# A change to a kernel

A Trainium2 kernel in raw Bass. Each change is traced through the code before it is run; then its result is given, and at the end why.

## The inputs

From the reference program:

~~~python
kernel_name = 'mk_dlrm_tower_d1_rec_r8_d4c152'
~~~

The reference program's inputs, by name, type and shape:

~~~text
dense_ctx: float32 [2048, 16]
ids: int32 [2048, 39]
tbl_0: float32 [1000, 32]
tbl_1: float32 [12500, 32]
tbl_2: float32 [1250, 32]
tbl_3: float32 [1250, 32]
tbl_4: float32 [1000, 32]
tbl_5: float32 [12500, 32]
tbl_6: float32 [1250, 32]
tbl_7: float32 [125000, 32]
tbl_8: float32 [1000, 32]
tbl_9: float32 [1000, 32]
tbl_10: float32 [125000, 32]
tbl_11: float32 [12500, 32]
tbl_12: float32 [125000, 32]
tbl_13: float32 [1250, 32]
tbl_14: float32 [125000, 32]
tbl_15: float32 [1250, 32]
tbl_16: float32 [1000, 32]
tbl_17: float32 [125000, 32]
tbl_18: float32 [1000, 32]
tbl_19: float32 [12500, 32]
tbl_20: float32 [1000, 32]
tbl_21: float32 [1250, 32]
tbl_22: float32 [12500, 32]
tbl_23: float32 [1250, 32]
tbl_24: float32 [1250, 32]
tbl_25: float32 [1250, 32]
tbl_26: float32 [125000, 32]
tbl_27: float32 [1250, 32]
tbl_28: float32 [1250, 32]
tbl_29: float32 [125000, 32]
tbl_30: float32 [1000, 32]
tbl_31: float32 [1000, 32]
tbl_32: float32 [1250, 32]
tbl_33: float32 [12500, 32]
tbl_34: float32 [1250, 32]
tbl_35: float32 [1000, 32]
tbl_36: float32 [1000, 32]
tbl_37: float32 [1000, 32]
tbl_38: float32 [1000, 32]
W_top1: float32 [208, 512]
b_top1: float32 [512]
W_top2: float32 [512, 256]
b_top2: float32 [256]
W_top3: float32 [256, 1]
L0_rec_W1: float32 [1521, 128]
L0_rec_W2: float32 [2496, 128]
~~~

## The kernel

This version passes the check below. Parts that the changes do not touch are left out, as marked.

~~~python
from contextlib import ExitStack
import concourse.bass as bass
from concourse import mybir
F32 = mybir.dt.float32
BF16 = mybir.dt.bfloat16
I32 = mybir.dt.int32
ALU = mybir.AluOpType
ACT = mybir.ActivationFunctionType
FIELDS = 39
DIM = 32
BATCH = 2048
TILE = 128
GROUPS = 4
BLOCKS = TILE // GROUPS
ROUNDS = BATCH // (2 * TILE)
QUARTERS = 4
QCOLS = TILE * DIM // QUARTERS
QBLOCKS = BLOCKS // QUARTERS
HALF = QCOLS // 2
HID = 64
FIN2 = 128
COPIES = 3
ROWS = COPIES * FIELDS
SHIFTS = (FIELDS + 1) // 2
CHUNKS = -(-SHIFTS // COPIES)
LAST_ROWS = (SHIFTS - COPIES * (CHUNKS - 1)) * FIELDS
HALF_F = (FIELDS + 1) // 2
# ... lines 28 to 40 stand in the diff
Y_LAST = AUX_END - QUARTERS
class Count:
    def __init__(self, start, n=0):
        self.start, self.n = start, n
    def next(self):
        self.n += 1
        return self.n
    def value(self, n=None):
        return self.start + (self.n if n is None else n)
def aux_start(i):
# ... lines 51 to 58 stand in the diff
    with ctx:
        def sb(name, shape, dt=F32):
            return ctx.enter_context(nc.sbuf_tensor(name, shape, dt))
        def pb(name, shape, dt=F32):
            return ctx.enter_context(nc.psum_tensor(name, shape, dt))
# ... lines 64 to 70 stand in the diff
        wt1_z2 = sb("wt1_z2", [128, TOP1])
        wt1_ctx = sb("wt1_ctx", [CTX, TOP1])
        wt2 = sb("wt2", [128, M1, TOP2])
        wt3 = sb("wt3", [128, M2])
        bias1 = sb("bias1", [128, M1])
        bias2 = sb("bias2", [128, M2])
        select = sb("select", [ROWS, 1 + CHUNKS, 128], BF16)
        eye_bf = sb("eye_bf", [128, 128], BF16)
        eye_f = sb("eye_f", [128, 128])
        ids_sb = [sb(f"ids_sb{p}", [TILE, FIELDS], I32) for p in range(2)]
        x_rows = [sb(f"x_rows{p}", [TILE, FIELDS * DIM]) for p in range(2)]
        x_gd = [sb(f"x_gd{p}", [128, PADDED, BLOCKS]) for p in range(2)]
        x_rest = sb("x_rest", [128, BLOCKS, FIELDS])
# ... lines 84 to 90 stand in the diff
        gram_h = sb("gram_h", [128, HALF_F, PAIR])
        gram_x = sb("gram_x", [128, HALF_F, PAIR])
        z1 = sb("z1", [128, PAIR])
        z2 = sb("z2", [128, PAIR])
        ctx_t = sb("ctx_t", [CTX, PAIR])
        top1 = sb("top1", [128, M1, PAIR])
        top2 = sb("top2", [128, M2, PAIR])
        y_sb = sb("y_sb", [1, PAIR])
        selected_ps = [pb(f"selected_ps{s}", [128, QCOLS]) for s in range(2)]
        hidden_ps = [pb(f"hidden_ps{q}", [128, HALF]) for q in range(2)]
        aux_ps = [pb(f"aux_ps{n}", [128, HALF]) for n in range(2)]
        gathers_begun = sem("gathers_begun")
        consts = sem("consts_loaded")
        casts = sem("casts_loaded")
        ids_loaded = [sem(f"ids_loaded{p}") for p in range(2)]
        gathered = [sem(f"gathered{p}") for p in range(2)]
        ctx_loaded = sem("ctx_loaded")
        cleared = sem("buffers_cleared")
        weights_ready = sem("pair_weights_summed")
        x_turned = sem("x_turned")
        high_ready = sem("high_part_ready")
        rest_ready = sem("rest_ready")
        mid_ready = sem("mid_part_ready")
        parts_ready = sem("x_parts_ready")
# ... lines 115 to 120 stand in the diff
        aux_ready = sem("aux_ready")
        aux_copied = sem("aux_copied")
# ... lines 123 to 129 stand in the diff
            (wt3[:], w_top3), (bias1[:], b_top1), (bias2[:], b_top2),
        ]
        CASTS = [(select[:], selection), (eye_bf[:], ident)]
        block = ctx.enter_context(nc.Block())
        @block.sync
        def _(sp):
            def load_ids(i, p):
                sp.dma_start(ids_sb[p][:], ids[bass.ds((2 * i + p) * TILE, TILE), :])\
                  .then_inc(ids_loaded[p], 16)
            def load_ctx(i):
                sp.dma_start(ctx_t[:], dense_t[:, bass.ds(i * PAIR, PAIR)]).then_inc(ctx_loaded, 16)
            def store_y(i):
                last = isinstance(i, int) and i == ROUNDS
                sp.wait_ge(aux_copied, aux_start(i) + (Y_LAST if last else Y_COPY))
# ... lines 144 to 162 stand in the diff
            def gather(i, p, first):
                if not first:
                    pool.wait_ge(x_turned, 2 * i + p - 1)
                pool.wait_ge(ids_loaded[p], 16 * (i + 1))
                pool.sem_inc(gathers_begun, 1)
                for f in range(FIELDS):
                    pool.indirect_dma_start(
                        out=x_rows[p][:, f * DIM:(f + 1) * DIM], out_offset=None,
                        in_=tables[f], in_offset=bass.IndirectOffsetOnAxis(ap=ids_sb[p][:, f:f + 1], axis=0),
                    ).then_inc(gathered[p], 16)
            for dst, src in CASTS:
                pool.dma_start(dst, src).then_inc(casts, 16)
            for p in range(2):
                gather(0, p, True)
            with pool.Fori(1, ROUNDS) as i:
                for p in range(2):
                    gather(i, p, False)
        @block.vector
        def _(dve):
            def turn(i, p):
                dve.wait_ge(gathered[p], 16 * FIELDS * (i + 1))
                nc.vector.transpose(x_gd[p][:, 0:FIELDS, :].rearrange("p f l -> p (f l)"),
                                    x_rows[p][:]).then_inc(x_turned, 1)
            def rest(t, p):
                dve.wait_ge(high_ready, t + 1)
                nc.vector.tensor_tensor(x_rest[:], x_gd[p][:, 0:FIELDS, :].rearrange("p f l -> p l f"),
                                        x_parts[:, :, 0, :], ALU.subtract).then_inc(rest_ready, 1)
            def low(t):
                dve.wait_ge(mid_ready, t + 1)
# ... lines 192 to 236 stand in the diff
            round_(0, first=True)
            with dve.Fori(1, ROUNDS - 1) as i:
                round_(i)
            round_(ROUNDS - 1, last=True)
        @block.scalar
        def _(act):
            def copy(out, in_):
                return nc.scalar.activation(out, in_, ACT.Copy)
            def high(t, p):
                act.wait_ge(x_turned, t + 1)
                copy(x_parts[:, :, 0, :], x_gd[p][:, 0:FIELDS, :].rearrange("p f l -> p l f"))\
                    .then_inc(high_ready, 1)
            def mid(t):
                act.wait_ge(rest_ready, t + 1)
                copy(x_parts[:, :, 1, :], x_rest[:]).then_inc(mid_ready, 1)
            def spread_x(p, part):
                if part == 0:
                    copy(hx[:, :, HID:HID + FIELDS], x_gd[p][:, 0:FIELDS, :].rearrange("p f l -> p l f"))
                    return
                rows = slice(DIM * (part - 1), DIM * part)
                last = copy(x_diag[rows, :, :, part - 1, :],
# ... lines 258 to 266 stand in the diff
            def aux(counts, work):
                n = counts.next()
                act.wait_ge(aux_ready, counts.value())
                work(aux_ps[(n - 1) % 2]).then_inc(aux_copied, 1)
            def x_turn(counts, p, q):
                aux(counts, lambda bank: copy(x_cols[p][:, q, :], bank[:].bitcast(BF16)[0:ROWS, :]))
            def hidden_turn(counts, q):
                out = hx[:, q * QBLOCKS:(q + 1) * QBLOCKS, 0:HID].rearrange("p (c m) k -> p m c k", c=2)
                aux(counts, lambda bank: copy(out, bank[:].rearrange("p (m c k) -> p m c k", c=2, k=HID)))
            def grams(counts, p, q, b):
                n = GRAM_BATCHES[b]
                l0 = q * QBLOCKS + sum(GRAM_BATCHES[:b])
                def work(bank):
                    view = bank[:, 0:n * GCOLS].rearrange("p (l a g f) -> p a l g f", a=2, g=GROUPS, f=HALF_F)
                    for to, rows in ((gram_h, 0), (gram_x, HID)):
                        cols = to[:, :, TILE * p:TILE * (p + 1)].rearrange("p f (g l) -> p l g f", g=GROUPS)
                        for a in range(2):
                            last = copy(cols[HID * a:HID * (a + 1), l0:l0 + n, :, :],
                                        view[rows:rows + HID, a, :, :, :])
                    return last
                aux(counts, work)
            def round_end(counts, step, i):
                def relu(out, bank, m0, bias, ms):
                    for k in range(ms):
                        last = nc.scalar.activation(out[:, m0 + k, :], bank[:, k * PAIR:(k + 1) * PAIR],
                                                    ACT.Relu, bias=bias[:, m0 + k:m0 + k + 1])
                    return last
                if step == "z":
                    aux(counts, lambda bank: copy(z2[:], bank[:, 0:PAIR]))
                    aux(counts, lambda bank: copy(z1[:], bank[:, 0:PAIR]))
                elif step == "top1":
                    aux(counts, lambda bank: relu(top1, bank, 0, bias1, 2))
                    aux(counts, lambda bank: relu(top1, bank, 2, bias1, 2))
                elif step == "top2":
                    aux(counts, lambda bank: relu(top2, bank, 0, bias2, 2))
                else:
                    act.wait_ge(y_free, i)
                    aux(counts, lambda bank: copy(y_sb[:], bank[0:1, 0:PAIR]))
            def quarter_end(counts, p, q):
                hidden_turn(counts, q)
# ... lines 307 to 362 stand in the diff
            high(0, 0)
            mid(0)
            aux_n = Count(0)
# ... lines 366 to 372 stand in the diff
            aux_n = round_(ROUNDS - 1, last=True)
            take_hidden(2 * QUARTERS * CHUNKS * ROUNDS, QUARTERS - 1)
            quarter_end(aux_n, 1, QUARTERS - 1)
            for step in ("z", "top1", "top2", "y"):
                round_end(aux_n, step, ROUNDS)
        @block.tensor
        def _(pe):
            def aux(counts, work, needs=None):
                n = counts.next()
                least = n - 2 if needs is None else max(n - 2, needs)
                if not isinstance(counts.start, int) or counts.start + least > 0:
                    pe.wait_ge(aux_copied, counts.value(least))
                work(aux_ps[(n - 1) % 2]).then_inc(aux_ready, 1)
                return n
            def x_turn(counts, t, p, q):
                if q == 0:
                    pe.wait_ge(parts_ready, t + 1)
                def work(bank):
                    for m in range(QBLOCKS):
                        last = nc.tensor.transpose(
                            bank[:].bitcast(BF16)[0:ROWS, m * 128:(m + 1) * 128],
                            x_parts[:, q * QBLOCKS + m, :, :].rearrange("p c f -> p (c f)"), eye_bf[:])
                    return last
                aux(counts, work)
            def hidden_turn(counts, n_copied, q):
                pe.wait_ge(hidden_copied, n_copied)
                def work(bank):
                    for m in range(HALF // 128):
                        cols = slice(m * 128, (m + 1) * 128)
                        last = nc.tensor.transpose(bank[:, cols], hidden[q % 2][:, cols], eye_f[:])
                    return last
                return aux(counts, work)
            def grams(counts, turned, n_spread, q, b):
                if b == 0:
                    pe.wait_ge(spread, n_spread)
                l0 = q * QBLOCKS + sum(GRAM_BATCHES[:b])
                def work(bank):
                    for m in range(GRAM_BATCHES[b]):
                        last = nc.tensor.matmul(
                            bank[:, m * GCOLS:(m + 1) * GCOLS], hx[:, l0 + m, :],
                            x_diag[:, l0 + m, :, :, :].rearrange("p a g f -> p (a g f)"),
                            start=True, stop=True)
                    return last
                return aux(counts, work, turned)
            def z_step(counts, needs):
                def second(bank):
                    for f in range(HALF_F):
                        last = nc.tensor.matmul(bank[:, 0:PAIR], w_second[:, f, :], gram_h[:, f, :],
                                                start=f == 0, stop=f == HALF_F - 1)
                    return last
                def first_(bank):
                    for f in range(HALF_F):
                        half = f % 2
                        last = nc.tensor.matmul(bank[HID * half:HID * (half + 1), 0:PAIR],
                                                w_final[:, f, :], gram_x[:, f, :],
                                                start=f < 2, stop=f >= HALF_F - 2)
                    return last
                aux(counts, second, needs)
                return aux(counts, first_, needs)
            def top1_step(counts, needs, i):
                pe.wait_ge(ctx_loaded, 16 * i)
                for h in range(2):
                    def work(bank):
                        for k in range(2):
                            cols = slice((2 * h + k) * 128, (2 * h + k + 1) * 128)
                            out = bank[:, k * PAIR:(k + 1) * PAIR]
                            nc.tensor.matmul(out, wt1_z1[:, cols], z1[:], start=True, stop=False)
                            nc.tensor.matmul(out, wt1_z2[:, cols], z2[:], start=False, stop=False)
                            last = nc.tensor.matmul(out, wt1_ctx[:, cols], ctx_t[:], start=False, stop=True)
                        return last
                    n = aux(counts, work, needs)
                return n
            def top2_step(counts, needs):
                def work(bank):
                    for k in range(M2):
                        out = bank[:, k * PAIR:(k + 1) * PAIR]
                        for m in range(M1):
                            last = nc.tensor.matmul(out, wt2[:, m, k * 128:(k + 1) * 128], top1[:, m, :],
                                                    start=m == 0, stop=m == M1 - 1)
                    return last
                return aux(counts, work, needs)
            def y_step(counts, needs):
                def work(bank):
                    for m in range(M2):
                        last = nc.tensor.matmul(bank[0:1, 0:PAIR], wt3[:, m:m + 1], top2[:, m, :],
# ... lines 458 to 534 stand in the diff
            pe.wait_ge(cleared, 4)
            pe.wait_ge(weights_ready, 1)
            aux_n = Count(0)
            for q in range(QUARTERS):
# ... lines 539 to 549 stand in the diff
            aux_n = round_(ROUNDS - 1, last=True)
            turned_n = hidden_turn(aux_n, 2 * QUARTERS * ROUNDS, QUARTERS - 1)
            for b in range(len(GRAM_BATCHES)):
                gram_n = grams(aux_n, turned_n, 2 * ROUNDS, QUARTERS - 1, b)
            z_n = z_step(aux_n, gram_n)
            top_n = top1_step(aux_n, z_n, ROUNDS)
            top_n = top2_step(aux_n, top_n)
            y_step(aux_n, top_n)
def build(nc, a, out):
    dlrm_tower(nc, a["dense_t"], a["ids"], [a[f"tbl_{f}"] for f in range(FIELDS)], a["w1_pairs"],
               a["w1_mirrored"], a["w1_final"], a["w2_pairs"], a["w_top1"], a["b_top1"], a["w_top2"],
               a["b_top2"], a["w_top3"], a["selection"], a["ident"], out)
def lay_out(inputs):
    import numpy as np
    w1 = np.asarray(inputs["L0_rec_W1"]).reshape(FIELDS, FIELDS, 2 * HID)
    w2 = np.asarray(inputs["L0_rec_W2"]).reshape(FIELDS, HID, FIN2)
    i = np.arange(FIELDS)
    pairs = np.zeros((COPIES, FIELDS, CHUNKS, HID), np.float32)
    mirrored = np.zeros((COPIES, FIELDS, CHUNKS, HID), np.float32)
    selection = np.zeros((COPIES, FIELDS, 1 + CHUNKS, 128), np.float32)
    for a in range(COPIES):
        selection[:, i, 0, a * FIELDS + i] = 1.0
        for c in range(CHUNKS):
            shift = COPIES * c + a
            if shift >= SHIFTS:
                continue
            j = (i + shift) % FIELDS
            pairs[a, :, c] = w1[i, j, :HID]
            if shift:
                mirrored[a, :, c] = w1[j, i, :HID]
            selection[:, j, 1 + c, a * FIELDS + i] = 1.0
    final = np.zeros((HALF_F, 2, HID, HID), np.float32)
    second = np.zeros((HALF_F, 2, HID, FIN2), np.float32)
    for f in range(FIELDS):
        final[f // 2, f % 2, :FIELDS] = w1[:, f, HID:]
        second[f // 2, f % 2] = w2[f]
    arrays = {
        "dense_t": np.asarray(inputs["dense_ctx"]).T,
        "ids": np.asarray(inputs["ids"]),
        "w1_pairs": pairs.reshape(ROWS, CHUNKS, HID),
        "w1_mirrored": mirrored.reshape(ROWS, CHUNKS, HID),
        "w1_final": final.transpose(1, 2, 0, 3).reshape(128, HALF_F, HID),
        "w2_pairs": second.transpose(1, 2, 0, 3).reshape(128, HALF_F, FIN2),
        "w_top1": np.asarray(inputs["W_top1"]),
        "b_top1": np.asarray(inputs["b_top1"]).reshape(M1, 128).T,
        "w_top2": np.asarray(inputs["W_top2"]),
        "b_top2": np.asarray(inputs["b_top2"]).reshape(M2, 128).T,
        "w_top3": np.asarray(inputs["W_top3"]).reshape(M2, 128).T,
        "selection": selection.reshape(ROWS, 1 + CHUNKS, 128),
        "ident": np.eye(128, dtype=np.float32),
    }
    for f in range(FIELDS):
# ... lines 602 to 615 left out
~~~

## The check

Each version is built for the chip and then run in the instruction-level simulator with its race detector on. The run must end, and the outputs must be finite and agree with the reference within bounds. A version can fail by a data race, a semaphore race, a deadlock, NaN or inf, wrong values, a read of memory that it has not written, or a refusal by the build. The simulator fills memory that was never written with NaN and refuses most reads of bytes that still belong to an earlier tile.

## Change 1, to the kernel above

~~~diff
--- before.py
+++ after.py
@@ -28,13 +28,19 @@
 PADDED = 2 * HALF_F
 GCOLS = 2 * GROUPS * HALF_F
 GRAM_BATCHES = (3, 3, 2)
-RING = 4
+SELECTED = 3
 TOP1, TOP2, CTX = 512, 256, 16
 M1, M2 = TOP1 // 128, TOP2 // 128
 PAIR = 2 * TILE
-A_AT = 5
-USES = CHUNKS + 1
-SPREAD_AT = {False: {0: (0, 1), 1: (2,), 2: (3,), 3: (4,)}, True: {0: (0, 1, 2, 3, 4)}}
+USES = SELECTED + 1
+BANK = {0: 0, 1: 1, 2: 0, "left": 1}
+SELECT_AFTER = {0: (2, 0), 1: ("left", 1), 3: (0, 1), 4: (1, 1)}
+PREPARE = {False: {"turn": (0, 0), "high": (0, 2), "rest": (0, 3), "mid": (0, 6), "low": (1, 1),
+                   "cols": {(2, 0): 0, (2, 1): 1, (3, 0): 2, (3, 1): 3}},
+           True: {"turn": (2, 3), "high": (2, 4), "rest": (2, 5), "mid": (2, 6), "low": (3, 0),
+                  "cols": {(3, 1): 0, (3, 2): 1, (3, 4): 2, (3, 6): 3}}}
+GRAM_AT = (4, 5, 6)
+SPREAD_AT = {False: {0: (0, 1), 1: (2, 3), 2: (4,)}, True: {0: (0, 1, 2, 3, 4)}}
 AUX_ROUND = 2 * (QUARTERS + QUARTERS * (1 + len(GRAM_BATCHES))) + 6
 AUX_END = 1 + len(GRAM_BATCHES) + 6
 Y_COPY = 2 * (1 + len(GRAM_BATCHES)) + 6
@@ -51,8 +57,8 @@
     return i * AUX_ROUND - (AUX_END - QUARTERS)
 def product_rows(chunk):
     return LAST_ROWS if chunk == CHUNKS - 1 else ROWS
-def uses_of_quarter():
-    return [*range(A_AT), "left", *range(A_AT, CHUNKS)]
+def is_shifted(chunk):
+    return chunk >= SELECTED
 def dlrm_tower(nc, dense_t, ids, tables, w1_pairs, w1_mirrored, w1_final, w2_pairs,
                w_top1, b_top1, w_top2, b_top2, w_top3, selection, ident, y):
     ctx = ExitStack()
@@ -64,7 +70,6 @@
         def sem(name):
             return ctx.enter_context(nc.semaphore(name))
         w_pair = sb("w_pair", [ROWS, CHUNKS, HID])
-        w_mirror = sb("w_mirror", [ROWS, CHUNKS, HID])
         w_final = sb("w_final", [128, HALF_F, HID])
         w_second = sb("w_second", [128, HALF_F, FIN2])
         wt1_z1 = sb("wt1_z1", [128, TOP1])
@@ -84,7 +89,8 @@
         x_parts = sb("x_parts", [128, BLOCKS, COPIES, FIELDS], BF16)
         x_cols = [sb(f"x_cols{p}", [ROWS, QUARTERS, QCOLS], BF16) for p in range(2)]
         left = [sb(f"left{q}", [ROWS, QCOLS]) for q in range(2)]
-        product = [sb(f"product{r}", [ROWS, QCOLS]) for r in range(RING)]
+        product = [sb(f"product{c}", [ROWS, QCOLS]) for c in range(CHUNKS)]
+        w_mirror = product[CHUNKS - 1][:, 0:CHUNKS * HID].rearrange("r (c k) -> r c k", k=HID)
         hidden = [sb(f"hidden{q}", [128, HALF]) for q in range(2)]
         hx = sb("hx", [128, BLOCKS, 2 * HID])
         x_diag = sb("x_diag", [128, BLOCKS, 2, GROUPS, HALF_F])
@@ -115,6 +121,7 @@
         spread = sem("x_spread")
         selected = sem("selected")
         left_copied = sem("left_copied")
+        shifted = {c: sem(f"chunk{c}_shifted") for c in range(CHUNKS) if is_shifted(c)}
         products = sem("products_ready")
         summed = sem("products_summed")
         hidden_copied = sem("hidden_copied")
@@ -123,7 +130,7 @@
         y_free = sem("y_free")
         y_stored = sem("y_stored")
         CONSTS = [
-            (w_pair[:], w1_pairs), (w_mirror[:], w1_mirrored), (eye_f[:], ident), (w_final[:], w1_final), (w_second[:], w2_pairs),
+            (w_pair[:], w1_pairs), (w_mirror, w1_mirrored), (eye_f[:], ident), (w_final[:], w1_final), (w_second[:], w2_pairs),
             (wt1_z1[0:HID, :], w_top1[0:HID, :]), (wt1_z1[HID:2 * HID, :], w_top1[0:HID, :]),
             (wt1_z2[:], w_top1[HID:HID + FIN2, :]), (wt1_ctx[:], w_top1[HID + FIN2:, :]),
             (wt2[:], w_top2.rearrange("(m p) n -> p m n", p=128)),
@@ -144,19 +151,42 @@
                 sp.dma_start(y[:, bass.ds((i - 1) * PAIR, PAIR)], y_sb[:]).then_inc(y_stored, 16)
                 sp.wait_ge(y_stored, 16 * i)
                 sp.sem_inc(y_free, 1)
-            def round_(i):
+            def next_ids(i):
                 for p in range(2):
                     sp.wait_ge(gathered[p], 16 * FIELDS * i)
                     load_ids(i, p)
-                store_y(i)
-                load_ctx(i)
+            def shift_right_factors(n_quarter, left_q):
+                for c in shifted:
+                    if c == SELECTED:
+                        sp.wait_ge(left_copied, n_quarter + 1)
+                    if isinstance(n_quarter, int) and n_quarter == 0:
+                        sp.wait_ge(weights_ready, 1)
+                    else:
+                        sp.wait_ge(summed, CHUNKS * n_quarter - CHUNKS + c + 1)
+                    copies = product_rows(c) // FIELDS
+                    for a in range(copies):
+                        shift = COPIES * c + a
+                        sp.dma_start(product[c][a * FIELDS:(a + 1) * FIELDS, :],
+                                     left[left_q][shift:shift + FIELDS, :]).then_inc(shifted[c], 16)
+            def round_(i, first=False, last=False):
+                for n in range(2 * QUARTERS):
+                    if n == 0 and not last:
+                        next_ids(i + 1)
+                    if n == 2 and not first:
+                        store_y(i)
+                        load_ctx(i)
+                    if not (last and n == 2 * QUARTERS - 1):
+                        shift_right_factors(2 * QUARTERS * i + n + 1, (n + 1) % 2)
             for p in range(2):
                 load_ids(0, p)
             for dst, src in CONSTS:
                 sp.dma_start(dst, src).then_inc(consts, 16)
             load_ctx(0)
-            with sp.Fori(1, ROUNDS) as i:
+            shift_right_factors(0, 0)
+            round_(0, first=True)
+            with sp.Fori(1, ROUNDS - 1) as i:
                 round_(i)
+            round_(ROUNDS - 1, last=True)
             store_y(ROUNDS)
         @block.gpsimd
         def _(pool):
@@ -192,45 +222,46 @@
                 nc.vector.tensor_tensor(x_parts[:, :, 2, :], x_rest[:], x_parts[:, :, 1, :],
                                         ALU.subtract).then_inc(parts_ready, 1)
             def round_(i, first=False, last=False):
-                sel = Count(2 * QUARTERS * USES * i + 1)
+                quarter = Count(2 * QUARTERS * i)
                 prod = Count(2 * QUARTERS * CHUNKS * i)
-                lefts = Count(2 * QUARTERS * i)
                 for p in range(2):
                     more = not (last and p == 1)
+                    first_tile = first and p == 0
                     i_next, p_next = (i, 1) if p == 0 else (i + 1, 0)
                     t_next = 2 * i + p + 1
+                    plan = PREPARE[first_tile]
                     for q in range(QUARTERS):
-                        lefts.next()
-                        for use in uses_of_quarter():
-                            sel.next()
-                            if use == "left":
-                                continue
-                            n = prod.next()
-                            rows = product_rows(use)
-                            if use == 0:
-                                dve.wait_ge(left_copied, lefts.value())
-                            skipped = int(not more and q == QUARTERS - 1 and use >= A_AT)
-                            dve.wait_ge(selected, sel.value() - skipped)
-                            if not first or n > RING:
-                                dve.wait_ge(summed, prod.value() - RING)
-                            nc.vector.tensor_tensor(
-                                product[(n - 1) % RING][0:rows, :], left[q % 2][0:rows, :],
-                                selected_ps[sel.n % 2][0:rows, :], ALU.mult).then_inc(products, 1)
-                            if more and (q, use) == (0, 0):
-                                if not (first and p == 0):
+                        for c in range(CHUNKS):
+                            rows = product_rows(c)
+                            if c == 0:
+                                dve.wait_ge(left_copied, quarter.value() + 1)
+                            if is_shifted(c):
+                                dve.wait_ge(shifted[c], (quarter.value() + 1) * (16 * rows // FIELDS))
+                                right = product[c][0:rows, :]
+                            else:
+                                dve.wait_ge(selected, quarter.value() * USES + c + 2)
+                                if not (first_tile and q == 0):
+                                    dve.wait_ge(summed, prod.value() + 1 - CHUNKS)
+                                right = selected_ps[c % 2][0:rows, :]
+                            prod.next()
+                            nc.vector.tensor_tensor(product[c][0:rows, :], left[q % 2][0:rows, :],
+                                                    right, ALU.mult).then_inc(products, 1)
+                            if more and (q, c) == plan["turn"]:
+                                if not first_tile:
                                     dve.wait_ge(spread, t_next - 1)
                                 turn(i_next, p_next)
-                            if more and (q, use) == (0, 4):
+                            if more and (q, c) == plan["rest"]:
                                 rest(t_next, p_next)
-                            if more and (q, use) == (1, 1):
+                            if more and (q, c) == plan["low"]:
                                 low(t_next)
+                        quarter.next()
             for p in range(2):
                 nc.vector.memset(x_gd[p][:, FIELDS:PADDED, :], 0.0).then_inc(cleared, 1)
             nc.vector.memset(hx[:, :, HID + FIELDS:2 * HID], 0.0).then_inc(cleared, 1)
             nc.vector.memset(x_diag[:].rearrange("p l a g f -> p (l a g f)"), 0.0).then_inc(cleared, 1)
             nc.vector.memset(y_sb[:], 0.0).then_inc(y_free, 1)
             dve.wait_ge(consts, 16 * len(CONSTS))
-            nc.vector.tensor_tensor(w_pair[:], w_pair[:], w_mirror[:], ALU.add).then_inc(weights_ready, 1)
+            nc.vector.tensor_tensor(w_pair[:], w_pair[:], w_mirror, ALU.add).then_inc(weights_ready, 1)
             turn(0, 0)
             rest(0, 0)
             low(0)
@@ -258,9 +289,9 @@
                             x_gd[p][rows, :, :].rearrange("p (f a) l -> p l a f", a=2))
                 if part == GROUPS:
                     last.then_inc(spread, 1)
-            def take_left(sel, q, ahead=1):
-                act.wait_ge(selected, sel.value(sel.n + ahead))
-                copy(left[q % 2][:], selected_ps[(sel.n + ahead) % 2][0:ROWS, :]).then_inc(left_copied, 1)
+            def take_left(n_quarter, q):
+                act.wait_ge(selected, n_quarter * USES + 1)
+                copy(left[q % 2][:], selected_ps[1][0:ROWS, :]).then_inc(left_copied, 1)
             def take_hidden(n_summed, q):
                 act.wait_ge(summed, n_summed)
                 copy(hidden[q % 2][:], hidden_ps[q % 2][:]).then_inc(hidden_copied, 1)
@@ -307,56 +338,44 @@
                 for b in range(len(GRAM_BATCHES)):
                     grams(counts, p, q, b)
             def round_(i, first=False, last=False):
-                sel = Count(2 * QUARTERS * USES * i + 1)
-                prod = Count(2 * QUARTERS * CHUNKS * i)
+                quarter = Count(2 * QUARTERS * i)
                 aux_n = Count(QUARTERS if first else aux_start(i))
                 for p in range(2):
                     more = not (last and p == 1)
-                    i_next, p_next = (i, 1) if p == 0 else (i + 1, 0)
+                    p_next = 1 - p
                     t = 2 * i + p
+                    plan = PREPARE[first and p == 0]
                     for q in range(QUARTERS):
                         before = (p, q - 1) if q else (1 - p, QUARTERS - 1)
                         has_before = not (first and (p, q) == (0, 0))
                         end_of_round = not first and (p, q) == (0, 1)
-                        for pos, use in enumerate(uses_of_quarter()):
-                            sel.next()
-                            if pos == 0:
-                                if has_before:
-                                    take_hidden(prod.value(), before[1])
+                        for c in range(CHUNKS):
+                            if c == 0 and has_before:
+                                take_hidden(quarter.value() * CHUNKS, before[1])
                             if q == 1:
-                                for part in SPREAD_AT[end_of_round].get(pos, ()):
+                                for part in SPREAD_AT[end_of_round].get(c, ()):
                                     spread_x(p, part)
-                            if pos == 0 and end_of_round:
+                            if c == 0 and end_of_round:
                                 round_end(aux_n, "z", i)
-                            if pos == 1 and q >= 2 and more:
-                                x_turn(aux_n, p_next, 2 * (q - 2))
-                            if pos == 2 and q >= 2 and more:
-                                x_turn(aux_n, p_next, 2 * (q - 2) + 1)
-                            if pos == 2 and q == 0 and more:
+                            if more and (q, c) in plan["cols"]:
+                                x_turn(aux_n, p_next, plan["cols"][q, c])
+                            if c == 2 and has_before:
+                                hidden_turn(aux_n, before[1])
+                            if c == 2 and (more or q < QUARTERS - 1):
+                                take_left(quarter.value() + 1, q + 1)
+                            if c == 2 and end_of_round:
+                                round_end(aux_n, "top1", i)
+                            if more and (q, c) == plan["high"]:
                                 high(t + 1, p_next)
-                            if pos == 3:
-                                if has_before:
-                                    hidden_turn(aux_n, before[1])
-                                if end_of_round:
-                                    round_end(aux_n, "top1", i)
-                            if pos == 4 and (more or q < QUARTERS - 1):
-                                take_left(sel, q + 1)
-                            if pos == 4 and has_before:
-                                grams(aux_n, *before, 0)
-                            if pos == 6:
-                                if has_before:
-                                    grams(aux_n, *before, 1)
-                                if end_of_round:
-                                    round_end(aux_n, "top2", i)
-                            if pos == 7:
-                                if q == 0 and more:
-                                    mid(t + 1)
-                                if has_before:
-                                    grams(aux_n, *before, 2)
-                                if end_of_round:
-                                    round_end(aux_n, "y", i)
-                            if use != "left":
-                                prod.next()
+                            if has_before and c in GRAM_AT:
+                                grams(aux_n, *before, GRAM_AT.index(c))
+                            if end_of_round and c == 5:
+                                round_end(aux_n, "top2", i)
+                            if end_of_round and c == 6:
+                                round_end(aux_n, "y", i)
+                            if more and (q, c) == plan["mid"]:
+                                mid(t + 1)
+                        quarter.next()
                 return aux_n
             act.wait_ge(cleared, 4)
             act.wait_ge(consts, 16 * len(CONSTS))
@@ -366,7 +385,7 @@
             for q in range(QUARTERS):
                 x_turn(aux_n, 0, q)
                 if q == 0:
-                    take_left(Count(1), 0, ahead=0)
+                    take_left(0, 0)
             round_(0, first=True)
             with act.Fori(1, ROUNDS - 1) as i:
                 round_(i)
@@ -458,77 +477,67 @@
                                                 start=m == 0, stop=m == M2 - 1)
                     return last
                 aux(counts, work, needs)
-            def select_into(n_selected, what, p, q):
+            def select_into(bank, what, p, q):
                 chunk = 0 if what == "left" else 1 + what
                 for h in range(2):
-                    last = nc.tensor.matmul(selected_ps[n_selected % 2][:, h * HALF:(h + 1) * HALF],
+                    last = nc.tensor.matmul(selected_ps[bank][:, h * HALF:(h + 1) * HALF],
                                             select[:, chunk, :], x_cols[p][:, q, h * HALF:(h + 1) * HALF],
                                             start=True, stop=True)
                 last.then_inc(selected, 1)
-            def sum_products(n, chunk, q):
+            def sum_products(chunk, q):
                 rows = product_rows(chunk)
                 for c in range(2):
                     last = nc.tensor.matmul(hidden_ps[q % 2][HID * c:HID * (c + 1), :],
                                             w_pair[0:rows, chunk, :],
-                                            product[(n - 1) % RING][0:rows, c * HALF:(c + 1) * HALF],
+                                            product[chunk][0:rows, c * HALF:(c + 1) * HALF],
                                             start=chunk == 0, stop=chunk == CHUNKS - 1)
                 last.then_inc(summed, 1)
             def round_(i, first=False, last=False):
-                sel = Count(2 * QUARTERS * USES * i + 1)
+                quarter = Count(2 * QUARTERS * i)
                 prod = Count(2 * QUARTERS * CHUNKS * i)
-                lefts = Count(2 * QUARTERS * i + 1)
-                hid = Count(2 * QUARTERS * i)
                 aux_n = Count(QUARTERS if first else aux_start(i))
-                order = [(p, q, use) for p in range(2) for q in range(QUARTERS) for use in uses_of_quarter()]
-                order += [(2, 0, 0), (2, 0, 1)]
-                for n_use, (p, q, use) in enumerate(order[:-2]):
-                    pos = n_use % USES
+                for p in range(2):
                     more = not (last and p == 1)
                     t = 2 * i + p
-                    before = (p, q - 1) if q else (1 - p, QUARTERS - 1)
-                    has_before = not (first and (p, q) == (0, 0))
-                    end_of_round = not first and (p, q) == (0, 1)
-                    if use == "left":
-                        lefts.next()
-                        if more or q < QUARTERS - 1:
-                            pe.wait_ge(left_copied, lefts.value())
-                    else:
-                        n = prod.next()
-                        pe.wait_ge(products, prod.value())
-                    p2, q2, use2 = order[n_use + 2]
-                    if use2 == "left":
-                        q2 += 1
-                    p2, q2 = p2 + q2 // QUARTERS, q2 % QUARTERS
-                    if not (last and p2 == 2):
-                        if (q2, use2) in ((0, "left"), (1, "left"), (2, "left"), (3, "left")):
-                            if q2 == 0:
-                                pe.wait_ge(aux_copied, aux_n.value(x_turned_n))
-                        select_into(sel.n + 2 + 1, use2, p2 % 2, q2)
-                    sel.next()
-                    if use != "left":
-                        if use == 0 and (not first or p or q >= 2):
-                            pe.wait_ge(hidden_copied, hid.value() - 1)
-                        sum_products(n, use, q)
-                    if pos == 0 and end_of_round:
-                        z_n = z_step(aux_n, gram_n)
-                    if pos in (0, 1) and q >= 2 and more:
-                        x_turn(aux_n, t + 1, 1 - p, 2 * (q - 2) + pos)
-                        x_turned_n = aux_n.n
-                    if pos == 2:
-                        if has_before:
-                            turned_n = hidden_turn(aux_n, hid.value(), before[1])
-                        if end_of_round:
-                            top_n = top1_step(aux_n, z_n, i)
-                    if has_before and pos in (4, 6, 7):
-                        b = (4, 6, 7).index(pos)
-                        n_spread = t + 1 if q else t
-                        gram_n = grams(aux_n, turned_n, n_spread, before[1], b)
-                    if end_of_round and pos == 6:
-                        top_n = top2_step(aux_n, top_n)
-                    if end_of_round and pos == 7:
-                        y_step(aux_n, top_n)
-                    if pos == USES - 1:
-                        hid.next()
+                    plan = PREPARE[first and p == 0]
+                    for q in range(QUARTERS):
+                        before = (p, q - 1) if q else (1 - p, QUARTERS - 1)
+                        has_before = not (first and (p, q) == (0, 0))
+                        end_of_round = not first and (p, q) == (0, 1)
+                        for c in range(CHUNKS):
+                            prod.next()
+                            if more and (q, c) in plan["cols"]:
+                                x_turn(aux_n, t + 1, 1 - p, plan["cols"][q, c])
+                                if plan["cols"][q, c] == 0:
+                                    turned_0 = aux_n.n
+                            if c in SELECT_AFTER:
+                                what, ahead = SELECT_AFTER[c]
+                                if more or q + ahead < QUARTERS:
+                                    if (what, ahead) == (1, 1):
+                                        pe.wait_ge(left_copied, quarter.value() + 2)
+                                    else:
+                                        pe.wait_ge(products, prod.value(prod.n - (c == 3)))
+                                    if what == "left" and q == QUARTERS - 1:
+                                        pe.wait_ge(aux_copied, aux_n.value(turned_0))
+                                    select_into(BANK[what], what, (p + (q + ahead) // QUARTERS) % 2,
+                                                (q + ahead) % QUARTERS)
+                            pe.wait_ge(products, prod.value())
+                            if c == 0 and (not first or p or q >= 2):
+                                pe.wait_ge(hidden_copied, quarter.value() - 1)
+                            sum_products(c, q)
+                            if c == 0 and end_of_round:
+                                z_n = z_step(aux_n, gram_n)
+                            if c == 2 and has_before:
+                                turned_n = hidden_turn(aux_n, quarter.value(), before[1])
+                            if c == 2 and end_of_round:
+                                top_n = top1_step(aux_n, z_n, i)
+                            if has_before and c in GRAM_AT:
+                                gram_n = grams(aux_n, turned_n, t + 1 if q else t, before[1], GRAM_AT.index(c))
+                            if end_of_round and c == 5:
+                                top_n = top2_step(aux_n, top_n)
+                            if end_of_round and c == 6:
+                                y_step(aux_n, top_n)
+                        quarter.next()
                 return aux_n
             pe.wait_ge(consts, 16 * len(CONSTS))
             pe.wait_ge(casts, 16 * len(CASTS))
@@ -539,11 +548,11 @@
                 x_turn(aux_n, 0, 0, q)
                 if q == 0:
                     pe.wait_ge(aux_copied, 1)
-                    select_into(0, "left", 0, 0)
-                    select_into(1, 0, 0, 0)
+                    select_into(BANK["left"], "left", 0, 0)
+                    select_into(BANK[0], 0, 0, 0)
             pe.wait_ge(aux_copied, QUARTERS)
             pe.wait_ge(left_copied, 1)
-            select_into(2, 1, 0, 0)
+            select_into(BANK[1], 1, 0, 0)
             round_(0, first=True)
             with pe.Fori(1, ROUNDS - 1) as i:
                 round_(i)
~~~

### Trace

1. Hunks in order:
 - Constants: RING goes; SELECTED=3, USES=4, and the tables BANK, SELECT_AFTER, PREPARE, GRAM_AT and SPREAD_AT arrive.
 - `is_shifted` replaces `uses_of_quarter`.
 - Buffers: `product` grows from 4 to 7, and `w_mirror` becomes a view of `product[6]`.
 - Semaphores: `shifted[3..6]`.
 - SP: `next_ids`, `shift_right_factors`, rounds peeled.
 - DVE: product loop, with in-place multiply for c>=3.
 - ACT: `take_left` from `selected_ps[1]`, schedule moved.
 - PE: `select_into` by bank, `sum_products` by chunk, schedule moved.

2. Values: ROWS=117, SHIFTS=20, CHUNKS=7, LAST_ROWS=78, QCOLS=1024, HALF=512. SBUF per partition in bytes:
 - Weights, constants and ids (w_pair to ids_sb, no mirror): 30552.
 - x_rows 9984, x_gd 10240, x_rest 4992, x_parts 7488, x_cols 16384: running 79640.
 - left 8192, product 28672, hidden 4096: 120600.
 - hx 16384, x_diag 20480, grams 40960: 198424.
 - z1, z2, ctx_t 3072, top1 and top2 6144, y_sb 1024: 208664.
 The Trainium skill gives about 208 KiB usable, 212992. The margin is over 4,000 bytes; rounding a few small tensors costs under 200. PSUM stays at 8 banks. It fits.

3. Are the shifted rows the right ones? `selection[:, i, 0, a * FIELDS + i] = 1.0` makes left row r hold field r mod 39. The DMA reads `left[left_q][shift:shift + FIELDS, :]` for shift 9 to 19, so rows end by 58 of 117. Row i gets field (i+shift) mod 39, matching `j = (i + shift) % FIELDS`. Chunk 6 has 78//39=2 copies, shifts 18 and 19. Right.

4. Is the mirror overwritten too early? The consts DMA fills `product[6][:, 0:448]`; DVE adds it after `consts`. The first SP shifts run under `sp.wait_ge(weights_ready, 1)`, raised by that add. Only 78 rows are then written, and only 78 are read (`product_rows`). Closed.

5. `shifted[c]` counts: three DMAs give 48 per quarter, two give 32. DVE waits (Q+1)*(16*117//39)=48(Q+1), or 32(Q+1): every DMA up to quarter Q in full. Could quarter Q+1's DMAs fill that count? They wait `summed` >= 7(Q+1)-7+c+1=7Q+c+1, a sum which PE issues after `products` 7Q+c+1, which follows the DVE wait. No early fill.

6. `product[c]` reuse: for c>=3 the same `summed` wait covers PE's read in the prior quarter. For c<3 DVE waits `prod.value() + 1 - CHUNKS`, taken before `next()`: 7Q+c-6=7(Q-1)+c+1, exactly chunk c of Q-1. Quarter 0 skips it, with nothing earlier in those buffers. The in-place multiply has matching input and output patterns, and both SBUF inputs start at partition 0, so quadrants agree.

7. Order of `selected`: the prologue gives left=1, chunk 0=2, chunk 1=3. Quarter Q adds chunk 2 at c=0 (4Q+4), left of Q+1 at c=1 (4Q+5), chunk 0 at c=3 (4Q+6), chunk 1 at c=4 (4Q+7). DVE waits 4Q+c+2; ACT waits 4n+1. These agree for Q=0, for Q=9 (left 37, chunks 38 to 40) and for Q=63, where `more or q + ahead < QUARTERS` drops only the next-tile selections.

8. Reuse of the two selection regions (two banks each):
 - Chunk 2 into region 0 waits `products` 7Q+1, the reader of chunk 0.
 - Left into region 1 waits 7Q+2, the reader of chunk 1.
 - Chunk 0 of Q+1 waits 7Q+4-1=7Q+3, the reader of chunk 2.
 - Chunk 1 of Q+1 waits `left_copied` Q+2, ACT's reader.
 No two engines meet in a bank.

9. Can ACT overwrite `left` while SP's DMAs still read it? `take_left(Q+1)` writes the buffer of Q-1. It waits `selected` 4Q+5, issued by PE after `products` 7Q+2. By then every product of Q-1 is finished, and each of its c>=3 products waited on the full `shifted[c]`. The chain DMA, DVE, PE, ACT is complete.

10. x_cols: in a normal tile the turns sit at (2,0),(2,1),(3,0),(3,1); in the first tile at (3,1),(3,2),(3,4),(3,6). Column 0 is guarded by `aux_n.value(turned_0)`, set before the left selection in the same trip. Column 1 is first used at (0,1) of the next tile: numbering first-tile column 0 as j, column 1 is j+1, and the gram j+7 already waited for j+5. Column 3 is j+6, covered by the next hidden turn's n-2 wait, well before (2,1).

11. Aux order on ACT and PE:
 - c=2: hidden, then top1.
 - c=5: gram, then top2.
 - c=6: gram, then y.
 - z comes at q=1 only, x turns at q>=2, so their differing code order never meets.
 The y copy is number 4+2+1+2+3+1+1=14, equal to Y_COPY. Round 0 ends at 4+16+20=40, equal to `aux_start(1)`=46-6. The final count is 358+10=368, equal to `aux_start(8)`+6.

12. Tile preparation: `turn` waits `spread` >= t_next-1=t, finishing tile t-1, the last user of that x_gd. `high` runs after ACT copied the earlier tile's column 3, so PE has read x_parts. `low` waits `mid_ready`, so x_rest and parts are ordered. Spread at q=1 follows ACT's copies of the previous tile's last grams at (0,4..6), hence PE is done with hx and x_diag.

13. Does SP, now on the critical path, block anything? Round i, n=0: `next_ids(i+1)` waits gathers of round i, which need only `x_turned` 2i, raised in round i-1. At n=2 `store_y(i)` waits y copied at quarter 1, c=6; shifts for quarter 2 were issued at n=1, so quarter 1 and quarter 2 can run. Shifts for quarter 3 need quarter 2 sums anyway. `load_ctx(i)` still follows `store_y(i)`; loads 0 to 7 satisfy 16*8.

14. Cycles elsewhere: DVE at c=3 needs SP, which needs `left_copied` Q+1 from ACT at Q-1, c=2, and sums of Q-1. ACT at Q, c=2 waits PE's hidden turn after sum 2, which needs DVE product 2 and select 2 from c=0. PE at c=4 waits `left_copied` Q+2; ACT reaches `take_left` before top1 and high. `mid` waits `rest` at DVE (0,3), and `low` comes at (1,1). In the first tile, (2,3) to (3,0) keep the same order. No cycle appears.

15. The removed ring waits and the old selection-count waits have replacements in steps 6 to 8; the `hidden_copied` wait at Q-1 remains for the two hidden banks. The riskiest new access is the SP DMA from `left` into `product[c]`; `dve.wait_ge(shifted[c], (quarter.value() + 1) * (16 * rows // FIELDS))` closes its read side and the `summed` wait its write side. No fault is found, so the forecast is that the version passes.

Verdict before the run: it passes the check (chance of passing: 87 in 100).

### Result

The version passed the check.

## Why change 1 passed

A near version deadlocked:

~~~text
DeadlockException: Deadlock detected!
simulate(): machine quiescent with 17 timeline(s) still parked — deadlock:
  core 0 I-2543: parked on SemWait { wait: SyncWait { sync_type: semaphore, id: 125, ant_name: Some("aux_ready"), wait_mode: sem_ge_imm, wait_value: Some(356), wait_reg: None }, receive_overhead_ns: 8 }
  core 0 I-4400: parked on SemWait { wait: SyncWait { sync_type: semaphore, id: 117, ant_name: Some("left_copied"), wait_mode: sem_ge_imm, wait_value: Some(65), wait_reg: None }, receive_overhead_ns: 12 }
[cut]
~~~

From that version to this one:

~~~diff
--- before.py
+++ after.py
@@ -513,9 +513,9 @@
                             if c in SELECT_AFTER:
                                 what, ahead = SELECT_AFTER[c]
-                                if (what, ahead) == (1, 1):
-                                    pe.wait_ge(left_copied, quarter.value() + 2)
-                                else:
-                                    pe.wait_ge(products, prod.value(prod.n - (c == 3)))
                                 if more or q + ahead < QUARTERS:
+                                    if (what, ahead) == (1, 1):
+                                        pe.wait_ge(left_copied, quarter.value() + 2)
+                                    else:
+                                        pe.wait_ge(products, prod.value(prod.n - (c == 3)))
                                     if what == "left" and q == QUARTERS - 1:
                                         pe.wait_ge(aux_copied, aux_n.value(turned_0))
~~~

It could most easily have broken in the last quarter, number 63. PE waits for a copy of the next quarter's left factor, and no next quarter exists. ACT makes that copy under `if c == 2 and (more or q < QUARTERS - 1)`. One copy comes from the prologue and one from each of quarters 0 to 62, so `left_copied` ends at 64. At c=4 PE's wait is for `quarter.value() + 2`, which is 63+2=65. The passing version puts that wait under `if more or q + ahead < QUARTERS:`. There `more` is false and 3+1 is not below 4, so it is skipped.

The near version has the waits outside that test. Its message shows a wait for `left_copied` at 65, which no increment supplies. The other printed line waits for `aux_ready` 356. The last round starts at 316; its first tile takes 26 aux uses and quarters 0 to 2 of the second take 12. So 355 is the hidden turn and 356 the first gram issued in quarter 63 (both for the blocks of quarter 62); PE issues that gram at c=4, after the wait for 65. The 356 line is thus likely ACT, held up by PE. The `products` waits that moved with it would have been met: 444 at c=3 is the third product of that quarter.

The rule comes from the code: a wait's target must not exceed the increments issued.

On a chip. No chip run of this version is shown, and a pass in the simulator leaves that open.

The trace in hindsight. The forecast was right. Steps 5 to 9 decided it: recounted, their counts and reuse chains hold. Step 7 quoted the guard `more or q + ahead < QUARTERS`, but only for selections. Step 14 wrote "PE at c=4 waits `left_copied` Q+2" without the last trip, where 65 faces a final 64 and the guard skips the wait. So the riskiest spot was left untested, and step 15 named the SP shifts instead.

Step 1 is false where it counts USES and SPREAD_AT among the names that arrive: both existed before; USES falls from 8 to 4, and SPREAD_AT is rewritten. Step 13 is too narrow where it says that the gathers "need only `x_turned` 2i": each also waits for `ids_loaded[p]`, whose load SP itself issued a round earlier (in its prologue for round 0), so its conclusion stands.

The space total of 208664 bytes, the y copy at 14 and the end at 368 recount correctly. The pass settles the space margin and the cycle question of step 14 for the simulator.

To carry over. When a schedule prefetches for the next quarter, compare each wait's target on the last trip with the total number of increments, and check that the wait lies under the same condition as the copy that raises the semaphore.
